# A change to a kernel

A Trainium2 kernel in raw Bass. Each change is traced through the code before it is run; then its result is given, and at the end why.

## The inputs

The reference program's inputs, by name, type and shape:

~~~text
L0_attn_x: float32 [16, 256, 128]
L0_attn_in_proj_w: float32 [772, 128]
L0_attn_conv_w: float32 [512, 4]
L0_attn_conv_b: float32 [512]
L0_attn_dt_bias: float32 [4]
L0_attn_A_log: float32 [4]
L0_attn_D: float32 [4]
L0_attn_norm_w: float32 [256]
L0_attn_out_proj_w: float32 [128, 256]
L0_attn_ln_w: float32 [128]
L0_attn_ln_b: float32 [128]
L0_ffn_w_q: float32 [128, 512]
L0_ffn_w_k: float32 [128, 512]
L0_ffn_w_gate: float32 [128, 64]
L0_ffn_value_experts: float32 [8, 8, 128, 64]
L0_ffn_output_experts: float32 [8, 8, 64, 128]
L1_attn_Wq: float32 [128, 128]
L1_attn_bq: float32 [128]
L1_attn_Wk: float32 [128, 128]
L1_attn_bk: float32 [128]
L1_attn_Wv: float32 [128, 128]
L1_attn_bv: float32 [128]
L1_attn_gamma: float32 [128]
L1_attn_beta: float32 [128]
L1_ffn_phi: float32 [128, 64, 32]
L1_ffn_W: float32 [64, 128, 128]
L1_ffn_b: float32 [64, 128]
~~~

## The kernel

This version passes the check below. Parts that the changes do not touch are left out, as marked.

~~~python
# ... lines 1 to 4 stand in the diff
F32R = mybir.dt.float32r
BF16 = mybir.dt.bfloat16
I32 = mybir.dt.int32
ALU = mybir.AluOpType
ACT = mybir.ActivationFunctionType
AX = mybir.AxisListType
NB, L, D = 16, 256, 128
P = 128
C = L // P
NH, HD = 4, 64
DI = NH * HD
NCH = (DI + 2 * D) // P
TAPS = 4
EPS = 1e-5
HB, DH, NE = 8, 64, 8
HP = HB // 2
SCALE = DH ** -0.5
NEG = -3.0e38
SCB = 3
HL = 16
WL = D // HL
SHIFT = 0.21
NX, NS = 64, 32
S = NX * NS
SB = S // P
XB = P // NS
TT = NB * C
BK, BB = 4, NB // 4
RSQRT_SEED = float(0x5F3759DF)
RSQRT_STEPS = 3
RSQRT_OPS = 3 + 4 * RSQRT_STEPS
LOG1P_TERMS = 7
def wait(eng, sem, value):
    if not isinstance(value, int) or value > 0:
        eng.wait_ge(sem, value)
def newton(pool, wait_apart, done, k, source, var, scale, eps, v, h, y, t):
    wait_apart(pool, source)
    pool.tensor_scalar(v[:], var, scale, eps, ALU.mult, ALU.add).then_inc(done, 1)
    wait_apart(pool, (done, k + 1))
    pool.tensor_scalar(h[:], v[:], -0.5, None, ALU.mult).then_inc(done, 1)
    pool.tensor_scalar(y[:].bitcast(I32), v[:].bitcast(I32), -0.5, RSQRT_SEED,
                       ALU.mult, ALU.add).then_inc(done, 1)
    for s in range(RSQRT_STEPS):
        wait(pool, done, k + 3 + 4 * s)
        pool.tensor_tensor(t[:], y[:], y[:], ALU.mult).then_inc(done, 1)
# ... lines 50 to 55 left out
def build(nc, x, xT, in_wT, conv_w, conv_b, dt_bias, A_log, Dh, norm_w, out_wT, ln_w, ln_b,
          w_q, w_k, w_gate, v_exp, o_exp, WqkvT, bq, bk, bv, gamma, beta, phi, W, b_exp,
          ident, causal, neg_blocks, strict_low, upper, head_of, rot, cosT, sinT, w8,
          out):
    x3_dram = nc.dram_tensor("x3_tok", (NB * L, D), F32, kind="Internal").ap()
    x3T_dram = nc.dram_tensor("x3_T", (D, NB * L), F32, kind="Internal").ap()
    ctx = ExitStack()
    with ctx:
        x3_stored = ctx.enter_context(nc.semaphore("x3_stored"))
        token_blocks(nc, ctx, x, xT, in_wT, conv_w, conv_b, dt_bias, A_log, Dh, norm_w, out_wT, ln_w, ln_b,
                     w_q, w_k, w_gate, v_exp, o_exp, WqkvT, bq, bk, bv, gamma, beta,
                     ident, causal, neg_blocks, strict_low, upper, head_of, rot, cosT, sinT, w8,
                     x3_dram, x3T_dram, x3_stored)
        soft_experts(nc, ctx, x3_dram, x3T_dram, x3_stored, phi, W, b_exp, ident, out)
def row(ap, n):
    return ap.rearrange("(a n) -> a n", a=1).to_broadcast([P, n])
def token_blocks(nc, kept, x, xT, in_wT, conv_w, conv_b, dt_bias, A_log, Dh, norm_w, out_wT, ln_w, ln_b,
                 w_q, w_k, w_gate, v_exp, o_exp, WqkvT, bq, bk, bv, gamma, beta,
                 ident, causal, neg_blocks, strict_low, upper, head_of, rot, cosT, sinT, w8,
                 x3_dram, x3T_dram, x3_stored):
    with ExitStack() as ctx:
        def sb(name, shape, dt=F32):
            return ctx.enter_context(nc.sbuf_tensor(name, [P] + shape, dt))
        def sem(name):
            return kept.enter_context(nc.semaphore(name))
        id_f = sb("id_f", [P])
# ... lines 82 to 134 left out
        sp = sb("sp", [TT, NH])
# ... lines 136 to 138 left out
        xt_in = sb("xt_in", [2, L])
# ... lines 140 to 184 left out
        on = sb("on", [C, HB * DH])
# ... lines 186 to 211 left out
        bank = [ctx.enter_context(nc.psum_tensor(f"bk{i}", [P, C, 512], F32)) for i in (0, 2)]
        ps_v = bank
        ps_s = [bank[k // 2][:, k % 2, :] for k in range(SCB)]
        ps_o = ctx.enter_context(nc.psum_tensor("ps_o", [P, C, 512], F32))
        ps_a = ctx.enter_context(nc.psum_tensor("ps_a", [P, 512], F32))
        ps_c = ctx.enter_context(nc.psum_tensor("ps_c", [P, 512], F32))
        ready = sem("ready")
        x_all_in = sem("x_all_in")
        oe_in = sem("oe_in")
        prep = sem("prep")
        prep_act = sem("prep_act")
        dt_ps = sem("dt_ps")
        soft = sem("soft")
        soft_act = sem("soft_act")
        x_in_sem = [sem(f"x_in_sem{u}") for u in range(2)]
        names = """a_step a_xbc_ps a_cin a_conv a_th a_xbc a_z_ps a_tz a_sz a_am a_seg_ps a_lx a_mx a_xt_ps a_xd
# ... lines 228 to 232 left out
            c_x3t_ps c_x3t c_x3""".split()
        q = {n: sem(n) for n in names}
        norms = {n: {k: sem(f"{n}_{k}") for k in ("moments", "rstd", "rows")}
# ... lines 236 to 238 left out
        CONSTS = [(id_f, ident), (causal_s, causal), (negb_f, neg_blocks), (low_s, strict_low), (upp_s, upper),
# ... lines 240 to 242 left out
        ROWS = [(dtb, dt_bias, NH), (alog, A_log, NH), (d_h, Dh, NH), (lnw, ln_w, D), (lnb, ln_b, D),
                (bv_s, bv, D), (gam, gamma, D), (bet, beta, D)]
        COLS = [(bq_s, bq), (bk_s, bk)]
        READY = 16 * (len(CONSTS) + len(ROWS) + len(COLS))
        PREP = 15
        PREP_ACT = 5
        def wait_apart(eng, *waits):
            for _, v in waits:
                eng.compute_val(v)
            eng.wait_ge(ready, READY)
            for s, v in waits:
                wait(eng, s, v)
# ... lines 255 to 269 left out
        def scale_rows(dve, n, src, dst, b):
            wait(dve, norms[n]["rstd"], RSQRT_OPS * (b + 1))
            for c in range(C):
                dve.tensor_scalar(dst[:, c, :], src[:, c, :], nbuf[n][1][:, c, 0:1], rstd_of(n)[:, c:c + 1],
                                  ALU.subtract, ALU.mult).then_inc(norms[n]["rows"], 1)
        block = ctx.enter_context(nc.Block())
        @block.sync
        def _(sp):
            sp.dma_start(x_all, xT).then_inc(x_all_in, 16)
            for dst, src in CONSTS:
                sp.dma_start(dst[:], src).then_inc(ready, 16)
            for dst, src, n in ROWS:
                sp.dma_start(dst[:], row(src, n)).then_inc(ready, 16)
            for dst, src in COLS:
                sp.dma_start(dst[:], src.rearrange("(p a) -> p a", a=1)).then_inc(ready, 16)
            sp.wait_ge(dt_ps, 1)
            sp.dma_start(oe[:], o_exp).then_inc(oe_in, 16)
            def load(b, u):
                for v in (b - 1, C * (b - 1), b * L):
                    sp.compute_val(v)
# ... lines 290 to 293 left out
                sp.dma_start(xt_in[:, u, :], xT[:, bass.ds(b * L, L)]).then_inc(x_in_sem[u], 16)
                sp.dma_start(x_in[:, u, :, :], x[bass.ds(b * L, L), :].rearrange("(c p) d -> p c d", p=P)
                             ).then_inc(x_in_sem[u], 16)
            def store(b):
                for v in (b + 1, b * L):
                    sp.compute_val(v)
                sp.wait_ge(x_all_in, 16)
                wait(sp, q["c_x3"], b + 1)
                sp.dma_start(x3_dram[bass.ds(b * L, L), :].rearrange("(c p) d -> p c d", p=P), x3[:]
# ... lines 303 to 305 left out
                sp.dma_start(x3T_dram[:, bass.ds(b * L, L)], x3T[:]).then_inc(x3_stored, 16)
# ... lines 307 to 309 left out
            with sp.Fori(1, NB // 2 - 1) as pair:
                for u in range(2):
                    load(2 * pair + u + 1, 1 - u)
                    store(2 * pair + u - 2)
# ... lines 314 to 318 left out
        def _(pe):
            def mm3(ps, lh, ll, rh, rl, first=True, last=True):
                pe.matmul(ps, lh, rh, start=first, stop=False, skip_group_check=True)
                pe.matmul(ps, lh, rl, start=False, stop=False, skip_group_check=True)
                return pe.matmul(ps, ll, rh, start=False, stop=last, skip_group_check=True)
            def a_xbc(b, u, r, half):
# ... lines 325 to 329 left out
                for j in range(2):
                    ch = DI + (2 * half + j) * P
                    last = pe.matmul(ps_a[:, j * L:(j + 1) * L], in_w[:, ch:ch + P], xt_in[:, u, :],
                                     start=True, stop=True, skip_group_check=True)
                last.then_inc(q["a_xbc_ps"], 1)
            def a_z(b, u):
# ... lines 336 to 338 left out
                for c in range(C):
                    last = pe.matmul(ps_a[:, c * DI:(c + 1) * DI], xt_in[:, u, c * P:(c + 1) * P], in_w[:, 0:DI],
# ... lines 341 to 350 left out
            def a_xt(b):
                wait(pe, q["a_xbc"], b + 1)
                wait(pe, q["a_lx"], C * b + 2)
                for c in range(C):
                    for j in range(2):
                        last = pe.transpose(ps_a[:, c * DI + j * P:c * DI + (j + 1) * P],
                                            xbc[:, j, c * P:(c + 1) * P], id_f[:])
                last.then_inc(q["a_xt_ps"], 1)
            def a_bg(b):
                wait(pe, q["a_xd"], 2 * b + 2)
                pe.transpose(ps_a[:, 0:P], xbc[:, 2, 0:P], id_f[:])
# ... lines 362 to 385 left out
            def a_yt(b, more):
                wait(pe, q["a_yg"], b + 1)
                if more:
                    wait(pe, q["a_cin"], 2 * b + 4)
                for j in range(2):
                    for c in range(C):
                        last = pe.transpose(ps_a[:, j * L + c * P:j * L + (c + 1) * P],
                                            yg[:, c, j * P:(j + 1) * P], id_f[:])
# ... lines 394 to 401 left out
            def a_x1t(b, u):
                wait(pe, q["a_x1"], b + 1)
                for c in range(C):
                    last = pe.transpose(ps_a[:, c * P:(c + 1) * P], x1[:, u, c, :], id_f[:])
# ... lines 406 to 432 left out
            def b_oht(b):
                wait(pe, q["b_gate"], 7 * b + 7)
                wait(pe, q["b_x2t"], b)
                pe.transpose(ps_o[:, 1, P:2 * P], oh[:].rearrange("p c h e -> p (c h e)"), id_f[:]
# ... lines 437 to 450 left out
            def b_turn(b, h):
# ... lines 452 to 454 left out
                for k in range(3):
                    last = pe.transpose(ps_v[1][:, 1, k * P:(k + 1) * P], pr[:, h % 2, k, :], id_f[:])
# ... lines 457 to 469 left out
            def b_ot(b):
                for c in range(C):
                    wait(pe, q["b_on"], C * b + c + 1)
                    for hp in range(HP):
                        last = pe.transpose(ps_v[0][:, hp // 2, (hp % 2) * L + c * P:(hp % 2) * L + (c + 1) * P],
                                            on[:, c, hp * P:(hp + 1) * P], id_f[:])
                last.then_inc(q["b_ot_ps"], 1)
            def b_mask(b, e):
# ... lines 478 to 484 left out
                for hp in range(HP):
                    for c in range(C):
                        rows = slice(64 * c, 64 * c + 64)
                        last = pe.matmul(ps_v[k][:, c, hp * P:(hp + 1) * P],
                                         pick[rows, hp, e, :, :].rearrange("p a k -> p (a k)"), ohT[rows, :],
# ... lines 490 to 498 left out
            def b_oat(b):
                wait(pe, q["b_oa"], b + 1)
                for c in range(C):
                    last = pe.transpose(ps_o[:, 1, c * P:(c + 1) * P], oa[:, c * P:(c + 1) * P], id_f[:])
                last.then_inc(q["b_oat_ps"], 1)
            def b_x2t(b, u, more):
                wait(pe, norms["lnB"]["rows"], C * (b + 1))
                if more:
                    wait(pe, q["b_eg"], b + 2)
                for c in range(C):
                    last = pe.transpose(ps_o[:, 1, L + c * P:L + (c + 1) * P], x2[:, u, c, :], id_f[:])
# ... lines 510 to 528 left out
            def c_krt(b):
                wait(pe, q["c_qr"], 3 * b + 3)
                for c in range(C):
                    last = pe.transpose(ps_c[:, c * P:(c + 1) * P], qr[:, 1, c * P:(c + 1) * P], id_f[:])
# ... lines 533 to 548 left out
            def c_x3t(b):
                wait(pe, q["c_x3"], b + 1)
                for c in range(C):
                    last = pe.transpose(ps_c[:, c * P:(c + 1) * P], x3[:, c, :], id_f[:])
                last.then_inc(q["c_x3t_ps"], 1)
            pe.wait_ge(x_all_in, 16)
            pe.wait_ge(ready, READY)
# ... lines 556 to 564 left out
            def slot(r, u, a, b, c, more):
# ... lines 566 to 601 left out
                for h in range(HB):
# ... lines 603 to 610 left out
                    if more and h == 5:
# ... lines 612 to 620 left out
                if more:
                    a_xbc(t + 1, 1 - u, r1, 1)
                if a:
                    a_yt(t, more)
# ... lines 625 to 642 left out
            with pe.Fori(1, NB // 2 - 1) as pair:
                for u in range(2):
                    slot(pair, u, True, True, True, True)
# ... lines 646 to 650 left out
        def _(act):
            def copy(dst, src):
                return nc.scalar.activation(dst, src, ACT.Copy)
# ... lines 654 to 758 left out
            act.wait_ge(ready, READY)
# ... lines 760 to 766 left out
            def slot(r, u, a, b, c, more):
# ... lines 768 to 796 left out
                for h in range(HB):
# ... lines 798 to 803 left out
                    if more and h == 5:
# ... lines 805 to 807 left out
                if more:
# ... lines 809 to 815 left out
                if more:
# ... lines 817 to 824 left out
            with act.Fori(1, NB // 2 - 1) as pair:
                for u in range(2):
                    slot(pair, u, True, True, True, True)
# ... lines 828 to 832 left out
        def _(dve):
            V = nc.vector
            def a_steps(b):
                wait_apart(dve, (q["a_xd"], 2 * b), (q["a_bg_ps"], b), (q["a_am"], C * b))
                V.tensor_copy(dt_b[:], dt_all[:, bass.ds(b * C, C), :]).then_inc(q["a_step"], 1)
                V.tensor_copy(a_b[:], a_all[:, bass.ds(b * C, C), :]).then_inc(q["a_step"], 1)
# ... lines 839 to 906 left out
            def a_res(b, u):
# ... lines 908 to 910 left out
                V.tensor_scalar(V_r[:], V_r[:], 0.5, None, ALU.mult).then_inc(norms["rms"]["rows"], 1)
                wait(dve, norms["rms"]["rows"], b + 1)
# ... lines 913 to 919 left out
            def a_ln1(b):
                scale_rows(dve, "ln1", ra, na, b)
                wait(dve, norms["ln1"]["rows"], C * (b + 1))
# ... lines 923 to 929 left out
            def a_ln2(b, u):
                wait(dve, norms["lnB"]["rows"], C * (b - 1))
                wait(dve, norms["ln2"]["rstd"], RSQRT_OPS * (b + 1))
                for c in range(C):
                    ins = V.tensor_scalar(x1[:, u, c, :], na[:, c, :], nbuf["ln2"][1][:, c, 0:1],
                                          rstd_of("ln2")[:, c:c + 1], ALU.subtract, ALU.mult)
                ins.then_inc(q["a_x1"], 1)
            def a_x1l(b, u):
                wait(dve, q["a_x1h"], b + 1)
                V.tensor_tensor(x1L[:, u, :], ps_a[:, 0:L], x1H[:, u, :].bitcast(F32), ALU.subtract
# ... lines 940 to 1057 left out
            def c_ln(b):
                scale_rows(dve, "lnC", rc2, ncn, b)
                wait(dve, norms["lnC"]["rows"], C * (b + 1))
# ... lines 1061 to 1066 left out
            def c_x3(b):
                wait(dve, norms["lnD"]["rstd"], RSQRT_OPS * (b + 1))
                wait(dve, x3_stored, 32 * b)
                for c in range(C):
                    ins = V.tensor_scalar(x3[:, c, :], n2[:, c, :], nbuf["lnD"][1][:, c, 0:1],
                                          rstd_of("lnD")[:, c:c + 1], ALU.subtract, ALU.mult)
                ins.then_inc(q["c_x3"], 1)
            dve.wait_ge(ready, READY)
            V.tensor_copy(id_b[:], id_f[:]).then_inc(prep, 1)
# ... lines 1076 to 1083 left out
            V.tensor_tensor(idfold[:], id_f[:, 0:64], id_f[:, 64:128], ALU.add).then_inc(prep, 1)
# ... lines 1085 to 1090 left out
            for n, (lo, full, hi) in enumerate(((wqL, wq_f, wqH), (wkL, wk_f, wkH), (wgL, wg_f, wgH))):
                dve.wait_ge(prep_act, n + 1)
                V.tensor_tensor(lo[:], full[:], hi[:].bitcast(F32), ALU.subtract).then_inc(prep, 1)
            dve.wait_ge(prep_act, 4)
            V.tensor_tensor(veL[:].rearrange("p e n -> p (e n)"), ve_f[:],
                            veH[:].rearrange("p e n -> p (e n)").bitcast(F32), ALU.subtract).then_inc(prep, 1)
# ... lines 1097 to 1126 left out
            def slot(r, u, a, b, c, more):
# ... lines 1128 to 1156 left out
                for h in range(HB):
# ... lines 1158 to 1171 left out
                    if more and h == 7:
# ... lines 1173 to 1177 left out
                for e in range(NE):
# ... lines 1179 to 1182 left out
                    if more and e == 1:
# ... lines 1184 to 1186 left out
                    if more and e == 3:
# ... lines 1188 to 1192 left out
                if more:
# ... lines 1194 to 1199 left out
            with dve.Fori(1, NB // 2 - 1) as pair:
                for u in range(2):
                    slot(pair, u, True, True, True, True)
            slot(NB // 2 - 1, 0, True, True, True, True)
            slot(NB // 2 - 1, 1, True, True, True, False)
            slot(NB // 2, 0, False, True, True, False)
            slot(NB // 2, 1, False, False, True, False)
        @block.gpsimd
        def _(pool):
            G = nc.gpsimd
            def a_am(b):
                for c in range(C):
                    wait_apart(pool, (q["a_step"], 2 * (b + 1)), (q["a_seg_ps"], C * b))
                    G.affine_select(out=am[:, c, :, :], in_=a_b[:, c, :].unsqueeze(2).to_broadcast([P, NH, P]),
                                    compare_op=ALU.is_ge, fill=0.0, base=0, pattern=[[0, NH], [1, P]],
                                    channel_multiplier=-1).then_inc(q["a_am"], 1)
            def c_km(b):
                wait_apart(pool, (q["c_g"], 2 * (b + 1)), (q["c_out_ps"], b))
                G.tensor_scalar(km[:], ks[:], 1.0 / L, SHIFT, ALU.mult, ALU.add).then_inc(q["c_km"], 1)
                wait_apart(pool, (q["c_km"], 2 * b + 1))
                G.tensor_scalar(kmh[:], h16[:], km[:], None, ALU.mult).then_inc(q["c_km"], 1)
            pool.wait_ge(ready, READY)
            pool.wait_ge(prep, PREP)
            def slot(r, u, a, b, c):
                t = 2 * r + u
                if c:
                    rsqrt(pool, "lnB", t - 2, 1.0, EPS, norms["lnB"]["moments"], 2 * C)
                if a:
                    a_am(t)
                if c:
                    c_km(t - 2)
                    rsqrt(pool, "lnC", t - 2, 1.0, 1e-12, norms["lnC"]["moments"], 2 * C)
                    rsqrt(pool, "lnD", t - 2, 1.0, EPS, norms["lnD"]["moments"], 2 * C)
                if a:
                    rsqrt(pool, "rms", t, 1.0 / DI, EPS, q["a_sq"], C)
                    rsqrt(pool, "ln1", t, 1.0, EPS, norms["ln1"]["moments"], 2 * C)
                    rsqrt(pool, "ln2", t, 1.0, EPS, norms["ln2"]["moments"], 2 * C)
            slot(0, 0, True, False, False)
            slot(0, 1, True, True, False)
            with pool.Fori(1, NB // 2) as pair:
                for u in range(2):
                    slot(pair, u, True, True, True)
            slot(NB // 2, 0, False, True, True)
            slot(NB // 2, 1, False, False, True)
# ... lines 1244 to 1263 stand in the diff
    mxb = sb("d_mxb", [P])
    nH = sb("d_nH", [P], F32R)
    nL = sb("d_nL", [P], F32R)
    ex = sb("d_ex", [2, C, BK, BB, P])
    sm = sb("d_sm", [P])
    sr = sb("d_sr", [P])
    slot_s = sb("d_slot", [XB, BK, BB, NS])
    ys = sb("d_ys", [2, BK, XB, D])
    lg = ctx.enter_context(nc.psum_tensor("d_lg", [P, BK, BB, P], F32))
    sl = ctx.enter_context(nc.psum_tensor("d_sl", [P, BK, BB, P], F32))
    ready = sem("d_ready")
    late = sem("d_late")
    x_in = [sem(f"d_x_in{c}") for c in range(C)]
    id_half = sem("d_id_half")
    w_in = [sem(f"d_w_in{u}") for u in range(2)]
    names = "lg_ps part max sub_ps ex sum mult slot_ps slot ys_ps ys y".split()
    q = {n: sem("d_" + n) for n in names}
    block = ctx.enter_context(nc.Block())
    READY = 16 * 2
    @block.sync
    def _(sp):
        sp.dma_start(phf[:], phi).then_inc(ready, 16)
        for c in range(C):
            sp.dma_start(xtf[:, :, c, :], x3T_dram.rearrange("p (b c t) -> p b c t", c=C, t=P)[:, :, c, :]
                         ).then_inc(x_in[c], 16)
        sp.dma_start(id_f[:], ident).then_inc(ready, 16)
        def load(s, u):
            for v in (BK * (s - 1), s * XB):
                sp.compute_val(v)
            sp.wait_ge(ready, READY)
            wait(sp, q["ys_ps"], BK * (s - 1))
            sp.dma_start(w[:, u, :, :], W[:, bass.ds(s * XB, XB), :]).then_inc(w_in[u], 16)
        def store(s, u):
            for v in (BK * (s + 1), s * NS):
                sp.compute_val(v)
            sp.wait_ge(ready, READY)
            wait(sp, q["y"], BK * (s + 1))
            for i in range(BB):
                batches = slice(i * BK * XB * D, (i + 1) * BK * XB * D)
                sp.dma_start(y_dram[bass.ds(s * NS, NS), batches],
                             ys[i * NS:(i + 1) * NS, u, :, :, :].rearrange("n k j e -> n (k j e)")
                             ).then_inc(y_stored[u], 16)
        load(0, 0)
# ... lines 1307 to 1312 stand in the diff
                store(2 * pair + u - 2, u)
        for u in range(2):
            store(SB - 2 + u, u)
        for u in range(2):
            sp.wait_ge(y_stored[u], 16 * BB * (SB // 2))
    @block.tensor
    def _(pe):
        def logits(s, c):
            g = C * s + c
            cols = bass.ds(s * P, P)
            for k in range(BK):
                wait(pe, q["ex"], BK * (g - 1) + k + 1 if not isinstance(g, int) or g else 0)
                for i in range(BB):
                    b = BK * i + k
                    last = pe.matmul(lg[:, k, i, :], xtf[:, b, c, :], phf[:, cols], start=(i == 0), stop=False,
                                     skip_group_check=True)
                last.then_inc(q["lg_ps"], 1)
        def subtract(s, c):
            wait(pe, q["max"], 3 * (C * s + c) + 3)
            for k in range(BK):
                pe.matmul(lg[:, k, :, :], id_r[:], nH[:].unsqueeze(1).to_broadcast([P, BB, P]), start=False,
                          stop=False, skip_group_check=True)
                pe.matmul(lg[:, k, :, :], id_r[:], nL[:].unsqueeze(1).to_broadcast([P, BB, P]), start=False,
                          stop=True, skip_group_check=True).then_inc(q["sub_ps"], 1)
        def slots(s, u, c, ks):
            wait(pe, q["mult"], C * s + c + 1)
            for k in ks:
                if c == 0:
                    wait(pe, q["ys"], BK * (s - 1) + k + 1 if not isinstance(s, int) or s else 0)
                for i in range(BB):
                    last = pe.matmul(sl[:, k, i, :], xs[:, (BK * i + k) * C + c, :], ex[:, u, c, k, i, :],
                                     start=(c == 0 and i == 0), stop=(c == C - 1), skip_group_check=True)
                last.then_inc(q["slot_ps"], 1)
        def experts(s, u, r, ks):
            wait(pe, w_in[u], 16 * (r + 1))
            for k in ks:
                wait(pe, q["slot"], BK * s + k + 1)
                for j in range(XB):
                    last = pe.matmul(sl[:, k, j, :], slot_s[:, j, k, :, :], w[:, u, j, :], start=(j == 0), stop=True,
                                     skip_group_check=True)
                last.then_inc(q["ys_ps"], 1)
        def block_of(r, u):
            s = 2 * r + u
            known = isinstance(s, int)
# ... lines 1357 to 1360 left out
            subtract(s, 0)
# ... lines 1362 to 1365 left out
            if known and s == 0:
                pe.wait_ge(x_in[1], 16)
            logits(s, 1)
            if not known or s >= 1:
                slots(s - 1, 1 - u, 0, (2, 3))
            subtract(s, 1)
            if not known or s >= 1:
                slots(s - 1, 1 - u, 1, (0, 1))
        pe.wait_ge(ready, READY)
        pe.wait_ge(id_half, 1)
        pe.wait_ge(x_in[0], 16)
        block_of(0, 0)
        pe.wait_ge(late, 32)
        block_of(0, 1)
        with pe.Fori(1, SB // 2) as pair:
            for u in range(2):
                block_of(pair, u)
        r = SB // 2 - 1
        experts(SB - 2, 0, r, (0, 1))
        slots(SB - 2, 0, 1, (2, 3))
        experts(SB - 2, 0, r, (2, 3))
        slots(SB - 1, 1, 0, range(BK))
        slots(SB - 1, 1, 1, range(BK))
        experts(SB - 1, 1, r, range(BK))
    @block.scalar
    def _(act):
        def exps(s, u, c):
            g = C * s + c
            for k in range(BK):
                wait(act, q["sub_ps"], BK * g + k + 1)
                if k == 0:
                    wait(act, q["slot_ps"], BK * (g - 3) if not isinstance(s, int) or s >= 2 else 0)
                nc.scalar.activation(ex[:, u, c, k, :, :], lg[:, k, :, :], ACT.Exp).then_inc(q["ex"], 1)
        def slots(s, ks):
            for k in ks:
                wait(act, q["slot_ps"], BK * (C * s + 1) + k + 1)
                wait(act, q["ys_ps"], BK * (s - 1) + k + 1 if not isinstance(s, int) or s else 0)
                nc.scalar.activation(slot_s[:, :, k, :, :], sl[:, k, :, :].rearrange("p b (j n) -> p j b n", j=XB),
                                     ACT.Copy).then_inc(q["slot"], 1)
        def outputs(s, u, r, ks):
            for k in ks:
                wait(act, q["ys_ps"], BK * s + k + 1)
                if k == 0:
                    wait(act, y_stored[u], 16 * BB * r)
# ... lines 1410 to 1415 stand in the diff
            if not known or s >= 2:
                outputs(s - 2, u, r - 1, (0, 1))
                slots(s - 2, (2, 3))
            exps(s, u, 0)
            if not known or s >= 2:
                outputs(s - 2, u, r - 1, (2, 3))
            exps(s, u, 1)
            if not known or s >= 1:
                slots(s - 1, (0, 1))
        for r in range(2):
            for u in range(2):
                block_of(r, u)
        with act.Fori(2, SB // 2) as pair:
            for u in range(2):
                block_of(pair, u)
        r = SB // 2 - 1
        outputs(SB - 2, 0, r, (0, 1))
        slots(SB - 2, (2, 3))
        outputs(SB - 2, 0, r, (2, 3))
        slots(SB - 1, range(BK))
        outputs(SB - 1, 1, r, range(BK))
    @block.vector
    def _(dve):
        V = nc.vector
        def greatest(g):
            for k in range(BK):
                wait(dve, q["lg_ps"], BK * g + k + 1)
                if k == 0:
                    wait(dve, q["max"], 3 * g)
                V.tensor_reduce(mp[:, k, :], lg[:, k, :, :].rearrange("p b s -> p s b"), AX.X, ALU.max
                                ).then_inc(q["part"], 1)
            wait(dve, q["part"], BK * (g + 1))
            V.tensor_reduce(mxb[:], mp[:].rearrange("p k s -> p s k"), AX.X, ALU.max).then_inc(q["max"], 1)
            wait(dve, q["max"], 3 * g + 1)
            wait(dve, q["sub_ps"], BK * g)
            V.tensor_scalar(nH[:], mxb[:], -1.0, None, ALU.mult).then_inc(q["max"], 1)
            wait(dve, q["max"], 3 * g + 2)
            V.scalar_tensor_tensor(nL[:], mxb[:], -1.0, nH[:].bitcast(F32), ALU.mult, ALU.subtract
                                   ).then_inc(q["max"], 1)
        def scaled(g, u, c):
            wait(dve, q["ex"], BK * (g + 1))
            wait(dve, q["mult"], g)
            V.tensor_reduce(sm[:], ex[:, u, c, :, :, :].rearrange("p k b s -> p s (k b)"), AX.X, ALU.add
                            ).then_inc(q["sum"], 1)
            wait(dve, q["sum"], 2 * g + 1)
            V.reciprocal(sr[:], sm[:]).then_inc(q["sum"], 1)
            wait(dve, q["sum"], 2 * g + 2)
            e = ex[:, u, c, :, :, :].rearrange("p k b s -> p (k b) s")
            V.tensor_tensor(e, e, sr[:].unsqueeze(1).to_broadcast([P, NB, P]), ALU.mult).then_inc(q["mult"], 1)
        def block_of(s, u):
            greatest(C * s)
            if not isinstance(s, int) or s:
# ... lines 1468 to 1473 stand in the diff
            for u in range(2):
                block_of(2 * pair + u, u)
        scaled(C * SB - 1, 1, 1)
    @block.gpsimd
    def _(pool):
        def bias(s, u):
            for k in range(BK):
                pool.compute_val(BK * s + k + 1)
            pool.compute_val(s * XB * D)
            for k in range(BK):
                pool.wait_ge(late, 32)
                wait(pool, q["ys"], BK * s + k + 1)
                y = ys[:, u, k, :, :].rearrange("p j e -> p (j e)")
                pool.tensor_tensor(y, y, bx[:, bass.ds(s * XB * D, XB * D)], ALU.add).then_inc(q["y"], 1)
        pool.wait_ge(late, 32)
        bias(0, 0)
        bias(1, 1)
# ... lines 1491 to 1506 stand in the diff
    yb = sb("e_yb", [2, SB, D])
    mxt = sb("e_mxt", [1])
    nmx = sb("e_nmx", [1])
    pr = sb("e_pr", [2, SB, P])
    prT = sb("e_prT", [SB, P])
    rs = sb("e_rs", [2])
    rr = sb("e_rr", [2])
    rx = sb("e_rx", [C, D])
    stt = sb("e_st", [C, 6])
    mv = sb("e_mv", [C, 2])
    v, h, y, t = (sb(f"e_n{k}", [C]) for k in range(4))
    xo = sb("e_xo", [2, C, D])
    lg = ctx.enter_context(nc.psum_tensor("e_lg", [P, 4, 512], F32))
# ... lines 1520 to 1533 stand in the diff
        eng.wait_ge(ready, READY)
        for s, value in waits:
# ... lines 1536 to 1551 stand in the diff
        def store(b, u):
            for value in (C * (b + 1), b * L):
                sp.compute_val(value)
            sp.wait_ge(ready, READY)
            wait(sp, q["rows"], C * (b + 1))
            sp.dma_start(out[bass.ds(b * L, L), :].rearrange("(c p) d -> p c d", p=P), xo[:, u, :, :]
                         ).then_inc(stored[u], 16)
        load(0, 0)
# ... lines 1560 to 1565 stand in the diff
            store(NB - 2 + u, u)
        for u in range(2):
            sp.wait_ge(stored[u], 16 * (NB // 2))
    @block.tensor
    def _(pe):
        def logits(b, u, c):
            n = C * b + c
            wait(pe, q["xl"], b + 1)
            wait(pe, q["pr"], n)
            cols = slice(c * P, (c + 1) * P)
            for k in range(4):
                part = slice(k * 512, (k + 1) * 512)
                pe.matmul(lg[:, k, :], xtH[:, u, cols], phH[:, part], start=True, stop=False, skip_group_check=True)
                pe.matmul(lg[:, k, :], xtH[:, u, cols], phL[:, part], start=False, stop=False,
                          skip_group_check=True)
                last = pe.matmul(lg[:, k, :], xtL[:, u, cols], phH[:, part], start=False, stop=True,
                                 skip_group_check=True)
            last.then_inc(q["lg_ps"], 1)
        def weigh(n, u, c):
            wait(pe, q["pr"], n + 1)
            for k in range(4):
                if k < 3:
                    wait(pe, q["tp"], 4 * (n - 1) + k + 2 if k < 2 else 4 * n)
                else:
                    wait(pe, q["tp"], 4 * n + 1)
                for j in range(4):
                    last = pe.transpose(tp[k % 3][:, j * P:(j + 1) * P], pr[:, c, 4 * k + j, :], id_f[:])
                last.then_inc(q["tp_ps"], 1)
            wait(pe, q["res"], n)
            for k in range(4):
                wait(pe, q["tp"], 4 * n + k + 1)
                for j in range(4):
                    s = 4 * k + j
# ... lines 1599 to 1607 stand in the diff
            if not first:
                weigh(C * b - 1, 1 - u, 1)
            logits(b, u, 1)
            pe.wait_ge(b_in[u], LOADS * (r + 1))
            weigh(C * b, u, 0)
        batch(0, 0, True)
        batch(0, 1)
        with pe.Fori(1, NB // 2) as pair:
            for u in range(2):
                batch(pair, u)
        weigh(TT - 1, 1, 1)
# ... lines 1619 to 1625 stand in the diff
            wait(act, q["max"], 2 * (n + 1))
            wait(act, q["tp_ps"], 4 * (n - 1))
            wait(act, q["inv"], n - 1)
            nc.scalar.activation(pr[:, c, :, :].rearrange("p a s -> p (a s)"), lg[:].rearrange("p a s -> p (a s)"),
                                 ACT.Exp, bias=nmx[:], accum_out=rs[:, c:c + 1]).then_inc(q["pr"], 1)
        def turned(n, ks):
            for k in ks:
                wait(act, q["tp_ps"], 4 * n + k + 1)
# ... lines 1634 to 1654 stand in the diff
        V = nc.vector
        def split(b, u):
            wait(dve, q["xh"], b + 1)
            wait(dve, q["lg_ps"], C * (b - 1))
            V.tensor_tensor(xtL[:, u, :], xtf[:, u, :], xtH[:, u, :].bitcast(F32), ALU.subtract
                            ).then_inc(q["xl"], 1)
        def greatest(n):
            wait(dve, q["lg_ps"], n + 1)
            wait(dve, q["max"], 2 * n)
            V.tensor_reduce(mxt[:], lg[:].rearrange("p a s -> p (a s)"), AX.X, ALU.max).then_inc(q["max"], 1)
            wait(dve, q["max"], 2 * n + 1)
            wait(dve, q["pr"], n)
            V.tensor_scalar(nmx[:], mxt[:], -1.0, None, ALU.mult).then_inc(q["max"], 1)
        def residual(n, u, c):
            wait(dve, q["pr"], n + 1)
            V.reciprocal(rr[:, c:c + 1], rs[:, c:c + 1]).then_inc(q["inv"], 1)
            wait(dve, q["inv"], n + 1)
            wait(dve, q["out_ps"], n + 1)
            V.scalar_tensor_tensor(rx[:, c, :], po[:, 0:D], rr[:, c:c + 1], xs[:, u, c, :], ALU.mult, ALU.add
                                   ).then_inc(q["res"], 1)
            wait(dve, q["res"], n + 1)
            V.bn_stats(stt[:, c, :], rx[:, c, :]).then_inc(q["moments"], 1)
            wait_apart(dve, (q["moments"], 2 * n + 1))
            V.bn_aggr(mv[:, c, :], stt[:, c, :]).then_inc(q["moments"], 1)
        def norm(b, u, r):
            wait(dve, q["rstd"], RSQRT_OPS * (b + 1))
            wait(dve, stored[u], 16 * r)
# ... lines 1682 to 1704 stand in the diff
    def _(pool):
        pool.wait_ge(ready, READY)
        def batch(b):
            newton(pool, wait_apart, q["rstd"], RSQRT_OPS * b, (q["moments"], 2 * C * (b + 1)),
                   mv[:, :, 1], 1.0, EPS, v, h, y, t)
        batch(0)
        batch(1)
        with pool.Fori(1, NB // 2) as pair:
            for u in range(2):
                batch(2 * pair + u)
def constants():
    import numpy as np
    f = np.float32
    i = np.arange(P)
    ident = np.eye(P, dtype=f)
    causal = (i[:, None] <= i[None, :]).astype(f)
    neg = np.zeros((P, 3, P), f)
    later = i[None, :] > i[:, None]
    neg[:, 0][later] = NEG
    neg[:, 2][later] = NEG
    strict = (i[:, None] > i[None, :]).astype(f)
    head_of = (i[:, None] // WL == i[None, :] // WL).astype(f)
    rot = np.zeros((P, P), f)
    rot[i[1::2], i[0::2]] = -1.0
    rot[i[0::2], i[1::2]] = 1.0
    inv = (f(1.0) / np.power(f(10000.0), np.arange(0, D, 2, dtype=f) / f(D))).astype(f)
    ang = (np.arange(L, dtype=f)[:, None] * inv).astype(f)
    cosT = np.repeat(np.cos(ang.astype(np.float64)).astype(f).T, 2, axis=0)
    sinT = np.repeat(np.sin(ang.astype(np.float64)).astype(f).T, 2, axis=0)
    w8 = np.broadcast_to(np.arange(NE, 0, -1).astype(f), (P, NE))
    return dict(ident=ident, causal=causal, neg_blocks=neg, strict_low=strict, upper=causal, head_of=head_of,
                rot=rot, cosT=cosT, sinT=sinT, w8=w8)
def layout(d):
    import numpy as np
    x = np.asarray(d["L0_attn_x"]).reshape(NB * L, D)
    wq, wk, wv = (np.asarray(d[f"L1_attn_W{n}"]).T for n in "qkv")
    a = dict(
        x=x, xT=x.T, in_wT=np.asarray(d["L0_attn_in_proj_w"]).T,
        conv_w=np.asarray(d["L0_attn_conv_w"]).reshape(NCH, P, TAPS).transpose(1, 0, 2),
        conv_b=np.asarray(d["L0_attn_conv_b"]).reshape(NCH, P).T,
        dt_bias=d["L0_attn_dt_bias"], A_log=d["L0_attn_A_log"], Dh=d["L0_attn_D"],
        norm_w=np.asarray(d["L0_attn_norm_w"]).reshape(2, P).T,
        out_wT=np.asarray(d["L0_attn_out_proj_w"]).T.reshape(2, P, D).transpose(1, 0, 2),
        ln_w=d["L0_attn_ln_w"], ln_b=d["L0_attn_ln_b"],
        w_q=d["L0_ffn_w_q"], w_k=d["L0_ffn_w_k"], w_gate=d["L0_ffn_w_gate"],
        v_exp=np.asarray(d["L0_ffn_value_experts"]).transpose(2, 0, 1, 3).reshape(D, NE * HB * DH),
        o_exp=np.asarray(d["L0_ffn_output_experts"]).reshape(NE, HP, 2, DH, D).transpose(2, 3, 1, 0, 4)
        .reshape(P, HP, NE, D),
        WqkvT=np.concatenate([wq, wk, wv], axis=1),
        bq=d["L1_attn_bq"], bk=d["L1_attn_bk"], bv=d["L1_attn_bv"],
        gamma=d["L1_attn_gamma"], beta=d["L1_attn_beta"],
        phi=np.asarray(d["L1_ffn_phi"]).reshape(D, S),
        W=np.asarray(d["L1_ffn_W"]).transpose(1, 0, 2), b_exp=np.asarray(d["L1_ffn_b"]).reshape(-1),
# ... lines 1758 to 1760 left out
def kernel(**inputs):
    import numpy as np
    import concourse.bacc as bacc
    from concourse.bass_utils import run_bass_kernel_spmd
    nc = bacc.Bacc("TRN2", target_bir_lowering=False, num_devices=1)
    arrays = layout(inputs)
    aps = {k: nc.dram_tensor(k, v.shape, mybir.dt.from_np(v.dtype), kind="ExternalInput").ap()
# ... lines 1768 to 1772 left out
~~~

## The check

Each version is built for the chip and then run in the instruction-level simulator with its race detector on. The run must end, and the outputs must be finite and agree with the reference within bounds. A version can fail by a data race, a semaphore race, a deadlock, NaN or inf, wrong values, a read of memory that it has not written, or a refusal by the build. The simulator fills memory that was never written with NaN and refuses most reads of bytes that still belong to an earlier tile.

## Change 1, to the kernel above

~~~diff
--- before.py
+++ after.py
@@ -1,4 +1,5 @@
 from contextlib import ExitStack
+from types import SimpleNamespace
 import concourse.bass as bass
 from concourse import mybir
 F32 = mybir.dt.float32
@@ -1244,20 +1245,25 @@
 def soft_experts(nc, kept, x3_dram, x3T_dram, x3_stored, phi, W, b_exp, ident, out):
     y_dram = nc.dram_tensor("y_slots", (SB * NS, NB * XB * D), F32, kind="Internal").ap()
     y_stored = [kept.enter_context(nc.semaphore(f"y_stored{u}")) for u in range(2)]
-    with ExitStack() as ctx:
-        dispatch(nc, ctx, kept, x3_dram, x3T_dram, phi, W, b_exp, ident, y_dram, y_stored)
-    with ExitStack() as ctx:
-        combine(nc, ctx, kept, x3_dram, x3T_dram, phi, ident, y_dram, out)
-def dispatch(nc, ctx, kept, x3_dram, x3T_dram, phi, W, b_exp, ident, y_dram, y_stored):
+    with ExitStack() as outer:
+        def sb(name, shape, dt=F32):
+            return outer.enter_context(nc.sbuf_tensor(name, [P] + shape, dt))
+        shared = SimpleNamespace(id_f=sb("d_id", [P]), phf=sb("d_phf", [S]), phH=sb("d_phH", [S], F32R),
+                                 phL=sb("d_phL", [S], F32R), xtf=sb("e_xtf", [2, L]),
+                                 xt_in=[kept.enter_context(nc.semaphore(f"e_xt_in{u}")) for u in range(2)])
+        with ExitStack() as ctx:
+            dispatch(nc, ctx, kept, shared, x3_dram, x3T_dram, phi, W, b_exp, ident, y_dram, y_stored)
+        with ExitStack() as ctx:
+            combine(nc, ctx, kept, shared, x3_dram, x3T_dram, y_dram, out)
+def dispatch(nc, ctx, kept, shared, x3_dram, x3T_dram, phi, W, b_exp, ident, y_dram, y_stored):
     def sb(name, shape, dt=F32):
         return ctx.enter_context(nc.sbuf_tensor(name, [P] + shape, dt))
     def sem(name):
         return kept.enter_context(nc.semaphore(name))
-    id_f = sb("d_id", [P])
+    id_f, phf = shared.id_f, shared.phf
     id_r = sb("d_idr", [P], F32R)
     xtf = sb("d_xtf", [NB, C, P])
     xs = sb("d_xs", [TT, D])
-    phf = sb("d_phf", [S])
     w = sb("d_w", [2, XB, D])
     bx = sb("d_bx", [SB * XB * D])
     mp = sb("d_mp", [BK, P])
@@ -1307,6 +1313,8 @@
         load(1, 1)
         sp.dma_start(xs[:], x3_dram.rearrange("(n p) d -> p n d", p=P)).then_inc(late, 16)
         sp.dma_start(bx[:], row(b_exp, S * D // NS)).then_inc(late, 16)
+        for u in range(2):
+            sp.dma_start(shared.xtf[:, u, :], x3T_dram[:, u * L:(u + 1) * L]).then_inc(shared.xt_in[u], 16)
         with sp.Fori(1, SB // 2) as pair:
             for u in range(2):
                 load(2 * pair + u, u)
@@ -1410,6 +1418,7 @@
                 nc.scalar.activation(ys[:, u, k, :, :], sl[:, k, :, :], ACT.Copy).then_inc(q["ys"], 1)
         act.wait_ge(ready, READY)
         nc.scalar.activation(id_r[:], id_f[:], ACT.Copy).then_inc(id_half, 1)
+        nc.scalar.activation(shared.phH[:], phf[:], ACT.Copy).then_inc(id_half, 1)
         def block_of(r, u):
             s = 2 * r + u
             known = isinstance(s, int)
@@ -1468,6 +1477,8 @@
                 scaled(C * s - 1, 1 - u, 1)
             greatest(C * s + 1)
             scaled(C * s, u, 0)
+        dve.wait_ge(id_half, 2)
+        V.tensor_tensor(shared.phL[:], phf[:], shared.phH[:].bitcast(F32), ALU.subtract).then_inc(id_half, 1)
         block_of(0, 0)
         block_of(1, 1)
         with dve.Fori(1, SB // 2) as pair:
@@ -1491,16 +1502,12 @@
         with pool.Fori(1, SB // 2) as pair:
             for u in range(2):
                 bias(2 * pair + u, u)
-def combine(nc, ctx, kept, x3_dram, x3T_dram, phi, ident, y_dram, out):
+def combine(nc, ctx, kept, shared, x3_dram, x3T_dram, y_dram, out):
     def sb(name, shape, dt=F32):
         return ctx.enter_context(nc.sbuf_tensor(name, [P] + shape, dt))
     def sem(name):
         return kept.enter_context(nc.semaphore(name))
-    id_f = sb("e_id", [P])
-    phf = sb("e_phf", [S])
-    phH = sb("e_phH", [S], F32R)
-    phL = sb("e_phL", [S], F32R)
-    xtf = sb("e_xtf", [2, L])
+    id_f, phH, phL, xtf, xt_in = shared.id_f, shared.phH, shared.phL, shared.xtf, shared.xt_in
     xtH = sb("e_xtH", [2, L], F32R)
     xtL = sb("e_xtL", [2, L], F32R)
     xs = sb("e_xs", [2, C, D])
@@ -1520,14 +1527,12 @@
     tp = [ctx.enter_context(nc.psum_tensor(f"e_tp{k}", [P, 512], F32)) for k in range(3)]
     po = ctx.enter_context(nc.psum_tensor("e_po", [P, 512], F32))
     ready = sem("e_ready")
-    halves = sem("e_halves")
-    halves_act = sem("e_halves_act")
     b_in = [sem(f"e_b_in{u}") for u in range(2)]
     stored = [sem(f"e_stored{u}") for u in range(2)]
     q = {n: sem("e_" + n) for n in "xh xl lg_ps max pr tp_ps tp out_ps inv res moments rstd rows".split()}
     block = ctx.enter_context(nc.Block())
-    READY = 32
-    LOADS = 16 * (2 + XB)
+    READY = 16
+    LOADS = 16 * (1 + XB)
     def wait_apart(eng, *waits):
         for _, value in waits:
             eng.compute_val(value)
@@ -1536,16 +1541,21 @@
             wait(eng, s, value)
     @block.sync
     def _(sp):
-        sp.dma_start(phf[:], phi).then_inc(ready, 16)
-        sp.dma_start(id_f[:], ident).then_inc(ready, 16)
+        def rows(b):
+            return x3_dram[bass.ds(b * L, L), :].rearrange("(c p) d -> p c d", p=P)
+        sp.dma_start(rr[0:1, 0:1], x3_dram[0:1, 0:1]).then_inc(ready, 16)
+        def load_xt(b, u):
+            for value in (C * (b - 1), b * L):
+                sp.compute_val(value)
+            sp.wait_ge(ready, READY)
+            wait(sp, q["lg_ps"], C * (b - 1))
+            sp.dma_start(xtf[:, u, :], x3T_dram[:, bass.ds(b * L, L)]).then_inc(xt_in[u], 16)
         def load(b, u):
             for value in (C * (b - 1), b * L) + tuple(b * (XB * D) + j * D for j in range(XB)):
                 sp.compute_val(value)
             sp.wait_ge(ready, READY)
             wait(sp, q["res"], C * (b - 1))
-            sp.dma_start(xtf[:, u, :], x3T_dram[:, bass.ds(b * L, L)]).then_inc(b_in[u], 16)
-            sp.dma_start(xs[:, u, :, :], x3_dram[bass.ds(b * L, L), :].rearrange("(c p) d -> p c d", p=P)
-                         ).then_inc(b_in[u], 16)
+            sp.dma_start(xs[:, u, :, :], rows(b)).then_inc(b_in[u], 16)
             for j in range(XB):
                 y_j = y_dram.rearrange("(k n) w -> n k w", n=NS)[:, :, bass.ds(b * (XB * D) + j * D, D)]
                 sp.dma_start(yb[j * NS:(j + 1) * NS, u, :, :], y_j).then_inc(b_in[u], 16)
@@ -1560,6 +1570,7 @@
         load(1, 1)
         with sp.Fori(1, NB // 2) as pair:
             for u in range(2):
+                load_xt(2 * pair + u, u)
                 load(2 * pair + u, u)
                 store(2 * pair + u - 2, u)
         for u in range(2):
@@ -1599,9 +1610,6 @@
                     last = pe.matmul(po[:, 0:D], prT[:, s, :], yb[:, u, s, :], start=(s == 0), stop=(s == SB - 1),
                                      skip_group_check=True)
             last.then_inc(q["out_ps"], 1)
-        pe.wait_ge(ready, READY)
-        pe.wait_ge(halves, 1)
-        pe.wait_ge(halves_act, 1)
         def batch(r, u, first=False):
             b = 2 * r + u
             logits(b, u, 0)
@@ -1619,7 +1627,7 @@
     @block.scalar
     def _(act):
         def split(b, u, r):
-            wait(act, b_in[u], LOADS * (r + 1))
+            wait(act, xt_in[u], 16 * (r + 1))
             wait(act, q["lg_ps"], C * (b - 1))
             nc.scalar.activation(xtH[:, u, :], xtf[:, u, :], ACT.Copy).then_inc(q["xh"], 1)
         def exps(n, c):
@@ -1634,21 +1642,23 @@
                 wait(act, q["out_ps"], n)
                 nc.scalar.activation(prT[:, 4 * k:4 * k + 4, :].rearrange("p a s -> p (a s)"), tp[k % 3][:],
                                      ACT.Copy).then_inc(q["tp"], 1)
-        act.wait_ge(ready, READY)
-        nc.scalar.activation(phH[:], phf[:], ACT.Copy).then_inc(halves_act, 1)
-        def batch(r, u, first=False):
+        def batch(r, u, first=False, more=True):
             b = 2 * r + u
-            split(b, u, r)
             if not first:
                 turned(C * b - 1, range(4))
             exps(C * b, 0)
+            if more:
+                split(b + 1, 1 - u, r + u)
             turned(C * b, range(4))
             exps(C * b + 1, 1)
+        split(0, 0, 0)
         batch(0, 0, True)
         batch(0, 1)
-        with act.Fori(1, NB // 2) as pair:
+        with act.Fori(1, NB // 2 - 1) as pair:
             for u in range(2):
                 batch(pair, u)
+        batch(NB // 2 - 1, 0)
+        batch(NB // 2 - 1, 1, more=False)
         turned(TT - 1, range(4))
     @block.vector
     def _(dve):
@@ -1682,23 +1692,25 @@
             for c in range(C):
                 V.tensor_scalar(xo[:, u, c, :], rx[:, c, :], mv[:, c, 0:1], y[:, c:c + 1], ALU.subtract, ALU.mult
                                 ).then_inc(q["rows"], 1)
-        dve.wait_ge(halves_act, 1)
-        V.tensor_tensor(phL[:], phf[:], phH[:].bitcast(F32), ALU.subtract).then_inc(halves, 1)
-        def batch(r, u, first=False):
+        def batch(r, u, first=False, more=True):
             b = 2 * r + u
-            split(b, u)
             greatest(C * b)
+            if more:
+                split(b + 1, 1 - u)
             if not first:
                 residual(C * b - 1, 1 - u, 1)
             greatest(C * b + 1)
             if not first:
                 norm(b - 1, 1 - u, r if u else r - 1)
             residual(C * b, u, 0)
+        split(0, 0)
         batch(0, 0, True)
         batch(0, 1)
-        with dve.Fori(1, NB // 2) as pair:
+        with dve.Fori(1, NB // 2 - 1) as pair:
             for u in range(2):
                 batch(pair, u)
+        batch(NB // 2 - 1, 0)
+        batch(NB // 2 - 1, 1, more=False)
         residual(TT - 1, 1, 1)
         norm(NB - 1, 1, NB // 2 - 1)
     @block.gpsimd
~~~

### Trace

1. The hunks in order.
 - Import of `SimpleNamespace`.
 - `soft_experts`: an outer stack now holds `d_id`, `d_phf`, `d_phH`, `d_phL` and `e_xtf`, and `kept` holds the semaphores `xt_in[0..1]`, all living across both blocks.
 - Dispatch SP: two loads into `shared.xtf`, 16 on each `xt_in[u]`.
 - Dispatch ACT: copy `phf` to `phH`, a second increment of `id_half`.
 - Dispatch DVE: waits `id_half` 2, writes `phL`, third increment.
 - Combine set-up: `halves` and `halves_act` go, READY 32 to 16, LOADS 96 to 80.
 - Combine SP: a one-element DMA into `rr[0:1, 0:1]` raises `ready`; `load_xt` is split from `load`.
 - Combine PE: three opening waits removed.
 - Combine ACT: opening `ready` wait and `phH` copy removed; `split` waits `xt_in` and runs one batch ahead.
 - Combine DVE: opening `halves_act` wait and `phL` removed; `split` runs one batch ahead.

2. Space. Dispatch tensors before the change come to about 137.5 KiB per partition (`bx` 32, `ex` 32, `xtf`, `xs` and `ys` 16 each, the rest smaller). The new ones add 8 + 8 + 2 = 18 KiB, giving about 155.5. The Trainium skill puts usable SBUF near 208 KiB, so this fits.

3. Could `id_half` be met by the wrong increment? ACT raises it to 1 with `id_r` and to 2 with `phH`. DVE's third follows `dve.wait_ge(id_half, 2)`. PE waits for 1, and the first increment is always the `id_r` copy. The chain is total, so this closes.

4. `phL` operands: `phf` is ready because ACT passed `act.wait_ge(ready, READY)` before `phH`, and DVE's wait for 2 follows that. The subtract has SBUF inputs on partitions 0 to 127, with an F32R output, the same form as the removed instruction. Legal.

5. Nobody waits for `id_half` 3. Does PE in combine read `phL` unordered? `logits` begins with `wait(pe, q["xl"], b + 1)`. DVE raises `xl` in `split`, issued after `phL` on the same engine; the Trainium skill calls the VectorE queue strict FIFO, and the engine-attached increment fires on completion. `phH` comes through `xh` from ACT, then `xl`. `id_f` was waited for by dispatch's PE itself through `ready`. All three are covered without the removed waits.

6. `xtf` slots. The first loads give `xt_in[0] = xt_in[1] = 16`; `split(0, 0, 0)` waits 16 and `split(1, 1, 0)` waits 16. For b = 2, `load_xt` waits `lg_ps` 2, meaning logits 0 and 1 are done, hence `xl >= 1`, hence both readers of slot 0 are finished. For b = 3 it waits 4, implying `xl >= 2`. Each second DMA on a semaphore follows the wait on its first, so counts do not mix.

7. Index `r + u`: from (r, 0) the next batch is (r, 1), using r; from (r, 1) it is (r + 1, 0), using r + 1. `Fori(1, 7)` covers batches 2 to 13, then 14, then 15 with `more=False`. `split(15)` occurs in batch 14. Splits number 16 on both engines.

8. `xtH` and `xtL` reuse: `split(b + 1)` waits `lg_ps` C * b, which covers logits of batch b - 1, the last user of slot 1 - u. Closed.

9. Does the earlier split make a cycle? In batch 1, ACT `split(2)` needs `load_xt(2)`, which needs only `lg_ps` 2. `load_xt(3)` stands behind `load(2)` (`res` 2) and `store(0)` (`rows` 2). DVE's batch 1 gives both through `residual(1)` and `norm(0)`, before `split(3)` in batch 2. For batch 3, `load_xt(4)` stands behind `load(3)` (`res` 4) and `store(1)`; DVE's batch 2 issues `residual(3)` and `norm(1)`. The pattern repeats by pair. No cycle appears.

10. LOADS: one `xs` DMA plus four `yb` DMAs, 5 * 16 = 80 = `16 * (1 + XB)`. PE waits for this before `weigh`, and the `xs` reader in `residual` waits `out_ps` behind it.

11. The placeholder DMA writes `rr[0, 0]` and raises `ready` to 16. `rr` is live: `V.reciprocal(rr[:, c:c + 1], rs[:, c:c + 1])` writes `rr[:, 0]` for n = 0, and the next instruction reads it. Is the reciprocal behind `ready`? Its wait is `wait(dve, q["pr"], 1)`.
 - `pr` 1 comes from ACT `exps(0)`, behind `max` 2, with `tp_ps` and `inv` waits vacuous.
 - `max` 2 comes from DVE `greatest(0)`, behind `lg_ps` 1.
 - `lg_ps` 1 comes from PE `logits(0)`, behind `xl` 1.
 - `xl` 1 comes behind `xh` 1, which comes behind `xt_in[0]` 16, raised by a DMA issued in dispatch.
 None of these touches `ready`.

12. Other DVE instructions before that reciprocal: `split(0)`, `greatest(0)`, `split(1)` (`xh` 2, from `xt_in[1]`) and `greatest(1)` (`lg_ps` 2, from `logits(0, 0, 1)`, which precedes PE's `b_in` wait). With `first=True`, `norm` is skipped. DVE's first `ready` wait in combine is the `wait_apart` before `bn_aggr`, after the reciprocal. The `out_ps` wait, which does lead through `b_in` to `ready`, also follows the reciprocal.

13. Could the boundary between blocks order it? The DMA is the first SP instruction of the combine block, so any boundary precedes both accesses and orders neither against the other. Formerly `dve.wait_ge(halves_act, 1)`, behind ACT's `ready` wait, stood at the top of DVE. The Trainium skill gives a DMA about 2 us of fixed cost and makes the completion semaphore the only sign that data has landed. In time the DMA probably lands before two rounds of logits finish, so values may well come out right, but no semaphore establishes it.

14. Weighing. Counters, slots, space and progress all close. What remains is the write of `rr[0, 0]` by the placeholder DMA against DVE's first reciprocal into the same four bytes, with no path between them. The missing order is certain on every schedule, while a wrong value would need an unusually late DMA. The forecast is a data race reported on `e_rr`; the doubt is whether the detector looks at order or only at overlap in time.

Verdict before the run: it fails with a data race (chance of passing: 24 in 100).

### Result

The version failed with a data race.

~~~text
RaceCondition: Single-core race (core 0)
WRITE(e_rr) without proper synchronization with prior op WRITE(e_rr) that updates e_ready to 16, but this WRITE only waited on e_ready >= 0. The prior op is SDMA packets on HWDGE queue of SP (qSPDynamicHW) engines 0 (#184 on engine 0).
Prior Instruction I-8644 :  SP DMACopy out=[dt.float32@e_rr_set:[[2, 1], [1, 1]]] in=[dt.float32@x3_tok_set:[[1, 1], [1, 1]]] queue=qSPDynamicHW mode=Copy oob_is_err=True cce_op=AluOpType.bypass single_packet=False ant_dge_precooked=True  update:S[e_ready]+=16
Current Instruction I-9606 : DVE Reciprocal wait:S[e_pr]>=1 out=[dt.float32@e_rr_set:[[2, 128], [1, 1]]] in=[dt.float32@e_rs_set:[[2, 128], [1, 1]]]  update:S[e_inv]++1
~~~

## Trying a fix

Steps 11 to 13 found this fault. The DMA that updates `e_ready` to 16 and DVE's `Reciprocal` both write `e_rr`; the reciprocal carries only `S[e_pr]>=1`, and neither the path behind that wait nor any earlier DVE wait leads to `ready`, hence the message's `e_ready >= 0`. DVE must wait for `READY` before `residual(0)`.

~~~diff
--- before.py
+++ after.py
@@ -1704,4 +1704,5 @@
                 norm(b - 1, 1 - u, r if u else r - 1)
             residual(C * b, u, 0)
+        dve.wait_ge(ready, READY)
         split(0, 0)
         batch(0, 0, True)
~~~

Every DVE write or read of `rr` now follows `ready` at 16, the full count of the placeholder DMA. SP issues that DMA first in the block and waits for nothing before it, so the new wait can close no cycle; it changes no count or space. A second race that the first hid remains possible, chiefly around the shared tensors or the splits that run ahead, but their printed waits close by count. Chance of passing: 86 in 100.

The patched version passed the check.

The run confirms that one wait on `ready` ahead of DVE's work closes the reported race, with no second fault behind it; the patched version was not run on a chip. This cures the fault and keeps the change. It orders slightly more than needed: `split(0, 0)`, `split(1, 1)` and the first two `greatest` calls now wait too, though they never touch `rr`. "DVE must wait" is too strong, since a destination that nothing else uses would also do.

## Why change 1 failed

The rule is that a DMA's write and an engine's read or write of the same bytes need an order between them; for this pair, with no block boundary between the two, that means a path of waits. Only the full completion increment shows that a DMA's data has landed. Before the change no DMA wrote `rr`, and DVE opened behind `halves_act`, so behind ACT's `ready` wait. A chip has the same missing order; a late DMA could overwrite the reciprocal before it is read. That it would be so late is unlikely, and not run.

The trace in hindsight. The forecast was right. Step 11 decided it, by following `pr` back to `xt_in[0]` without meeting `ready`; steps 12 and 13 closed the other ways to order the pair.

Step 12 holds in "DVE's first `ready` wait in combine is the `wait_apart` before `bn_aggr`, after the reciprocal": every line of `combine` stands in the listing or the diff, and no DVE line before that reciprocal waits on `ready`.

The result settles the doubt in step 14: the detector objects to missing order, whatever the likely timing. The patched version keeps the shared tensors, the early splits and `phL` in dispatch, and it passed, which agrees with steps 2 to 9, though no run tested those hunks one by one.

To carry over. When a placeholder DMA is added just to raise a semaphore, find every other access to its destination bytes and check that each is ordered behind that semaphore or before the DMA, above all where the same change removes opening waits from an engine.
